# Attention heads scheduled in pairs: scores, softmax, probability transposes and value products regrouped, with the layernorm steps shifted by one

A Trainium2 kernel in raw Bass for eight cores, reviewed for correctness before it was run.

## The reference

~~~python
import numpy as np
import jax
import jax.numpy as jnp
def _softmax(x, axis=-1):
    return jax.nn.softmax(x, axis=axis)
def _gelu(x):
    return jax.nn.gelu(x, approximate=True)
def _silu(x):
    return jax.nn.silu(x)
def _sigmoid(x):
    return jax.nn.sigmoid(x)
def _layernorm(x, axis=-1, eps=1e-5):
    m = jnp.mean(x, axis=axis, keepdims=True)
    v = jnp.var(x, axis=axis, keepdims=True)
    return (x - m) / jnp.sqrt(v + eps)
def _scatter_add(tgt, idx, src, axis=0):
    return tgt.at[idx].add(src)
def _segment_sum(src, seg, n):
    return jax.ops.segment_sum(src, seg, n)
kernel_name = 'mk_seq_preln_d1_jaxref_1024_c8040d'
def setup_inputs(seed: int = 0):
    np.random.seed(seed)
    _w = jnp.asarray
    def _L0_attn_setup():
        import jax, jax.numpy as jnp
        import numpy as np
        HEAD = 8
        BLOCK = 64
        D_MODEL = 1024
        key = jax.random.key(seed)
        ks = jax.random.split(key, 9)
        d = D_MODEL
        s = 0.02
        return {'src': jax.random.normal(ks[0], (4, 4096, d), dtype=jnp.float32), 'Wq': jax.random.normal(ks[1], (d, d), dtype=jnp.float32) * s, 'bq': jax.random.normal(ks[2], (d,), dtype=jnp.float32) * s, 'Wk': jax.random.normal(ks[3], (d, d), dtype=jnp.float32) * s, 'bk': jax.random.normal(ks[4], (d,), dtype=jnp.float32) * s, 'Wv': jax.random.normal(ks[5], (d, d), dtype=jnp.float32) * s, 'bv': jax.random.normal(ks[6], (d,), dtype=jnp.float32) * s, 'Wo': jax.random.normal(ks[7], (d, d), dtype=jnp.float32) * s, 'bo': jax.random.normal(ks[8], (d,), dtype=jnp.float32) * s}
    _L0_attn_in = _L0_attn_setup()
    def _L0_ffn_setup():
        import jax, jax.numpy as jnp
        import numpy as np
        import math
        BETA = 0.9
        THRESHOLD = 1.0
        NUM_STEPS = 5
        ALPHA = 2.0
        @jax.custom_vjp
        def spike_fn(u):
            return (u > 0).astype(u.dtype)
        def _spike_fwd(u):
            return (spike_fn(u), u)
        def _spike_bwd(u, g):
            s = jnp.pi / 2.0 * ALPHA * u
            return (g * (ALPHA / 2.0) / (1.0 + s * s),)
        spike_fn.defvjp(_spike_fwd, _spike_bwd)
        key = jax.random.key(seed)
        k1, k2, k3 = jax.random.split(key, 3)
        n_embd = 1024
        x = jax.random.normal(k1, (4, 2048, n_embd), dtype=jnp.float32)
        W_fc = jax.random.normal(k2, (4 * n_embd, n_embd), dtype=jnp.float32) / math.sqrt(n_embd)
        W_proj = jax.random.normal(k3, (n_embd, 4 * n_embd), dtype=jnp.float32) / math.sqrt(4 * n_embd)
        return {'x': x, 'W_fc': W_fc, 'W_proj': W_proj}
    _L0_ffn_in = _L0_ffn_setup()
    _d = {
        "L0_attn_src": _L0_attn_in["src"],
        "L0_attn_Wq": _L0_attn_in["Wq"],
        "L0_attn_bq": _L0_attn_in["bq"],
        "L0_attn_Wk": _L0_attn_in["Wk"],
        "L0_attn_bk": _L0_attn_in["bk"],
        "L0_attn_Wv": _L0_attn_in["Wv"],
        "L0_attn_bv": _L0_attn_in["bv"],
        "L0_attn_Wo": _L0_attn_in["Wo"],
        "L0_attn_bo": _L0_attn_in["bo"],
        "L0_ffn_W_fc": _L0_ffn_in["W_fc"],
        "L0_ffn_W_proj": _L0_ffn_in["W_proj"],
    }
    _x0 = _d["L0_attn_src"]
    _d["L0_attn_src"] = jax.random.normal(jax.random.fold_in(jax.random.key(seed), 1), (8, 2048, 1024), dtype=_x0.dtype)
    del _x0
    return _d
def reference(L0_attn_src, L0_attn_Wq, L0_attn_bq, L0_attn_Wk, L0_attn_bk, L0_attn_Wv, L0_attn_bv, L0_attn_Wo, L0_attn_bo, L0_ffn_W_fc, L0_ffn_W_proj):
    def _L0_attn_ref(src, Wq, bq, Wk, bk, Wv, bv, Wo, bo):
        import jax, jax.numpy as jnp
        import numpy as np
        HEAD = 8
        BLOCK = 64
        D_MODEL = 1024
        B, S, D = src.shape
        H, bs = (HEAD, BLOCK)
        dk = D // H
        nb = S // bs
        q = (src @ Wq + bq).reshape(B, nb, bs, H, dk)
        k = (src @ Wk + bk).reshape(B, nb, bs, H, dk)
        v = (src @ Wv + bv).reshape(B, nb, bs, H, dk)
        scores = jnp.einsum('bnqhd,bnkhd->bhnqk', q, k) * dk ** (-0.5)
        probs = jax.nn.softmax(scores, axis=-1)
        out = jnp.einsum('bhnqk,bnkhd->bnqhd', probs, v).reshape(B, S, D)
        return out @ Wo + bo
    def _L0_ffn_ref(x, W_fc, W_proj):
        import jax, jax.numpy as jnp
        import numpy as np
        import math
        BETA = 0.9
        THRESHOLD = 1.0
        NUM_STEPS = 5
        ALPHA = 2.0
        @jax.custom_vjp
        def spike_fn(u):
            return (u > 0).astype(u.dtype)
        def _spike_fwd(u):
            return (spike_fn(u), u)
        def _spike_bwd(u, g):
            s = jnp.pi / 2.0 * ALPHA * u
            return (g * (ALPHA / 2.0) / (1.0 + s * s),)
        spike_fn.defvjp(_spike_fwd, _spike_bwd)
        h = jnp.square(jax.nn.relu(jnp.einsum('bsd,fd->bsf', x, W_fc)))
        y = jnp.einsum('bsf,df->bsd', h, W_proj)
        def step(mem, _):
            reset = jax.lax.stop_gradient(spike_fn(mem - THRESHOLD))
            mem_new = BETA * mem + y - reset * THRESHOLD
            spk = spike_fn(mem_new - THRESHOLD)
            return (mem_new, spk)
        mem0 = jnp.zeros_like(y)
        _, spks = jax.lax.scan(step, mem0, None, length=NUM_STEPS)
        return jnp.sum(spks, axis=0) / NUM_STEPS
    x = L0_attn_src
    x = x + _L0_attn_ref(_layernorm(x, axis=-1), L0_attn_Wq, L0_attn_bq, L0_attn_Wk, L0_attn_bk, L0_attn_Wv, L0_attn_bv, L0_attn_Wo, L0_attn_bo)
    x = x + _L0_ffn_ref(_layernorm(x, axis=-1), L0_ffn_W_fc, L0_ffn_W_proj)
    return x
~~~

## The kernel before

This version passed the check below.

~~~python
from contextlib import ExitStack
import numpy as np
import concourse.bass as bass
import concourse.mybir as mybir
from concourse.bass_utils import run_bass_kernel_spmd
F32 = mybir.dt.float32
BF16 = mybir.dt.bfloat16
ALU = mybir.AluOpType
AX = mybir.AxisListType
ACT = mybir.ActivationFunctionType
T = 2048
D = 1024
F = 4096
DKS = float(128 ** (-0.5))
EPS = 1e-5
BETA = 0.9
THRESHOLD = 1.0
NUM_STEPS = 5
def spikes(y):
    f = np.float32
    mem, total = f(0.0), 0
    for _ in range(NUM_STEPS):
        reset = f(THRESHOLD) if mem - f(THRESHOLD) > 0 else f(0.0)
        mem = f(f(f(BETA) * mem) + y) - reset
        total += bool(mem - f(THRESHOLD) > 0)
    return total
def spike_levels():
    levels = []
    for k in range(1, NUM_STEPS + 1):
        lo, hi = np.float32(0.0), np.float32(4.0)
        while np.nextafter(lo, hi) < hi:
            mid = np.float32((np.float64(lo) + np.float64(hi)) / 2)
            if spikes(mid) >= k:
                hi = mid
            else:
                lo = mid
        levels.append(float(lo))
    return levels
def qk_keys(p, heads=range(8)):
    return [(kind, p, h) for h in heads for kind in "qk"]
def v_keys(p):
    return [("v", p, tt, half) for half in range(2) for tt in range(4)]
EARLY_UP = 21
def block_keys(b):
    if b == -1:
        return qk_keys(0)
    if b == 0:
        return qk_keys(1, range(4)) + v_keys(0) + qk_keys(1, range(4, 8)) + v_keys(1)
    if b < 3:
        return qk_keys(b + 1) + v_keys(b + 1)
    return [("up", 0, fc) for fc in range(EARLY_UP)]
def turn_p_head(b, s):
    h = (s - (11 if b == 0 else 3)) // 2
    return h if b >= 0 and s % 2 == 1 and 0 <= h < 8 else None
def values_head(b, s):
    return turn_p_head(b, s - 3)
HALVED = 3
WARM, WARM_ASK, WARM_AGAIN = 30, 7, 6
def main_order():
    keys = []
    for b in range(-1, 4):
        keys += block_keys(b)
        if b >= 0:
            keys += [("o", b, tt, half) for tt in range(4) for half in range(2)]
    keys += [("up", 0, fc) for fc in range(EARLY_UP, 32)]
    for t in range(1, 4):
        keys += [("up", t, fc) for fc in range(32)]
    return {k: n for n, k in enumerate(keys)}
LN_STATS, LN_RSTD, LN_SCALE, LN_BLOCKS = 0, 1, 2, 3
def ln_unit(b, s, step):
    first, apart = {-1: (3, 3), 0: (14, 4)}.get(b, (2, 4))
    n, rest = divmod(s - first - step, apart)
    return 4 * (b + 2) + n if b <= 2 and rest == 0 and 0 <= n < 4 else None
def ln_turn(b, s):
    return ln_unit(b, s, 3) if b == -1 else None
BY_DMA = 8
LAST = [(2, 0, 512), (2, 512, 512), (3, 0, 512), (3, 512, 256), (3, 768, 256)]
def turn_order():
    keys = [("x", 0)]
    for b in range(-1, 4):
        for s in range(len(block_keys(b))):
            if (i := ln_turn(b, s)) is not None:
                keys.append(("x", i))
            if (h := turn_p_head(b, s)) is not None:
                keys.append(("pt", b, h))
    return {k: n for n, k in enumerate(keys)}
def build_nc():
    nc = bass.Bass("TRN2", target_bir_lowering=False)
    x_h = nc.dram_tensor("x", [T, D], F32, kind="ExternalInput").ap()
    wq_h = nc.dram_tensor("Wq", [8, 128, 1024], F32, kind="ExternalInput").ap()
    wk_h = nc.dram_tensor("Wk", [8, 128, 1024], F32, kind="ExternalInput").ap()
    wv_h = nc.dram_tensor("Wv", [2, 128, 4096], F32, kind="ExternalInput").ap()
    wo_h = nc.dram_tensor("Wo", [128, 8192], F32, kind="ExternalInput").ap()
    bias_h = nc.dram_tensor("bqkv", [128, 24], F32, kind="ExternalInput").ap()
    bo_h = nc.dram_tensor("bo", [D], F32, kind="ExternalInput").ap()
    w1_h = nc.dram_tensor("Wfc", [8, 128, 4096], F32, kind="ExternalInput").ap()
    w2_h = nc.dram_tensor("Wpr", [8, 128, 4096], F32, kind="ExternalInput").ap()
    out_h = nc.dram_tensor("out", [T, D], F32, kind="ExternalOutput").ap()
    x2_h = nc.dram_tensor("x2", [T, D], F32, kind="Internal").ap()
    ctx = ExitStack()
    e = ctx.enter_context
    base = (nc.sbuf_base + 63) // 64 * 64
    def at(name, offset, cols, dtype):
        return nc.alloc_sbuf_tensor_at(name, [128, cols], dtype, offset=base + offset)
    W1A, WQ, WK, WV, WO = 0, 49152, 65536, 81920, 98304
    WORK = 114688
    wq_sb = at("wq_sb", WQ, 8192, BF16)
    wk_sb = at("wk_sb", WK, 8192, BF16)
    wv_sb = at("wv_sb", WV, 8192, BF16)
    wo_sb = at("wo_sb", WO, 8192, BF16)
    xnt = [at(f"xnt_{i}", WORK + 8192 * i, 4096, BF16) for i in range(2)]
    q_sb = at("q_sb", WORK + 16384, 4096, BF16)
    k_sb = at("k_sb", WORK + 24576, 4096, BF16)
    V_AT, ATTN_AT = WORK + 32768, WORK + 40960
    v_sb = at("v_sb", V_AT, 4096, BF16)
    attn_sb = at("attn_sb", ATTN_AT, 4096, BF16)
    p_sb = [at(f"p_sb_{i}", WORK + 57344 + 512 * i, 256, BF16) for i in range(8)]
    bo_sb = at("bo_sb", WORK + 61440, 1024, F32)
    h_sb = [at(f"h_sb_{i}", WORK + 1024 * i, 512, BF16) for i in range(32)]
    xn2t = at("xn2t", WORK + 49152, 4096, BF16)
    blk = [at("blk_0", W1A + 32768, 4096, BF16), at("blk_1", WORK, 4096, BF16),
           at("blk_2", WORK + 57344, 4096, BF16)]
    w1_at = [W1A + 8192 * i for i in range(6)] + [WQ, WQ + 8192]
    w2_at = [WK, WK + 8192, WV, WV + 8192, V_AT, ATTN_AT, WO, WO + 8192]
    w1_sb = [at(f"w1_sb_{i}", a, 4096, BF16) for i, a in enumerate(w1_at)]
    w2_sb = [at(f"w2_sb_{i}", a, 4096, BF16) for i, a in enumerate(w2_at)]
    xs = [at(f"xs_{i}", W1A + 32768 + 4096 * i, 1024, F32) for i in range(4)]
    xl = [at(f"xl_{i}", WORK + 65536 + 4096 * i, 1024, F32) for i in range(2)]
    xr = [at(f"xr_{i}", WORK + 73728 + 4096 * i, 1024, F32) for i in range(4)]
    xn = [at(f"xn_{i}", WORK + 90112 + 2048 * i, 1024, BF16) for i in range(2)]
    e_sb = [at(f"e_sb_{i}", WORK + 94208 + 1024 * i, 256, F32) for i in range(2)]
    pt_sb = [at(f"pt_sb_{i}", WORK + 96256 + 512 * i, 256, BF16) for i in range(2)]
    acc_sb = at("acc_sb", WORK + 94208, 1024, BF16)
    SMALL = WORK + 97280
    ident = at("ident", SMALL, 128, BF16)
    bias_sb = at("bias_sb", SMALL + 256, 24, F32)
    bqs_sb = at("bqs_sb", SMALL + 352, 8, F32)
    eps_sb = at("eps_sb", SMALL + 384, 1, F32)
    stat = [at(f"stat_{i}", SMALL + 416 + 64 * i, 12, F32) for i in range(2)]
    mv = [at(f"mv_{i}", SMALL + 544 + 32 * i, 2, F32) for i in range(2)]
    lnv = [at(f"lnv_{i}", SMALL + 608 + 32 * i, 1, F32) for i in range(2)]
    rstd = [at(f"rstd_{i}", SMALL + 672 + 32 * i, 1, F32) for i in range(2)]
    nmax = at("nmax", SMALL + 736, 4, F32)
    ssum = at("ssum", SMALL + 768, 4, F32)
    rsum = at("rsum", SMALL + 800, 4, F32)
    table_sb = at("table_sb", SMALL + 832, 1, F32)
    ps_m = [e(nc.psum_tensor(f"ps_m{i}", [128, 512], F32)) for i in range(3)]
    ps_t = e(nc.psum_tensor("ps_t", [128, 1024], BF16))
    ps_y = [e(nc.psum_tensor(f"ps_y{i}", [128, 1024], F32)) for i in range(2)]
    ps_s = [ps_y[0][:, 0:512], ps_y[0][:, 512:1024]]
    ps_v = ps_y[1]
    ps_x = [None] + [y.bitcast(BF16) for y in (ps_y[0][:, 512:1024], ps_v[:, 0:512], ps_v[:, 512:1024])]
    def sem(name):
        return e(nc.semaphore(name))
    ld_xr = [sem(f"ld_xr{i}") for i in range(4)]
    ld_xs = [sem(f"ld_xs{i}") for i in range(4)]
    ld_xl = [sem(f"ld_xl{i}") for i in range(2)]
    ld_bias, ld_bo, ld_wo = sem("ld_bias"), sem("ld_bo"), sem("ld_wo")
    ld_wq = [sem(f"ld_wq{i}") for i in range(8)]
    ld_wk = [sem(f"ld_wk{i}") for i in range(8)]
    ld_wv = [sem(f"ld_wv{i}") for i in range(2)]
    ld_w1 = [sem(f"ld_w1{i}") for i in range(8)]
    ld_w2 = [sem(f"ld_w2{i}") for i in range(8)]
    st_x2 = [sem(f"st_x2{i}") for i in range(4)]
    st_out = [sem(f"st_out{i}") for i in range(4)]
    st_last = sem("st_last")
    full_m = [sem(f"full_m{i}") for i in range(3)]
    free_m = [sem(f"free_m{i}") for i in range(3)]
    full_t, free_t = sem("full_t"), sem("free_t")
    full_x, free_x = sem("full_x"), sem("free_x")
    ve_blk = sem("ve_blk")
    ld_turn = [sem(f"ld_turn{i}") for i in range(2)]
    full_s, free_s = sem("full_s"), sem("free_s")
    full_v, free_v = sem("full_v"), sem("free_v")
    full_y, free_y = sem("full_y"), sem("free_y")
    ac_ln, ac_rstd, ac_exp = sem("ac_ln"), sem("ac_rstd"), sem("ac_exp")
    ve_var, ve_xn, ve_p, ve_sq = sem("ve_var"), sem("ve_xn"), sem("ve_p"), sem("ve_sq")
    ve_bqs, ve_eps, ve_out = sem("ve_bqs"), sem("ve_eps"), sem("ve_out")
    ve_c = sem("ve_c")
    gp_id, ve_zero, pe_warm = sem("gp_id"), sem("ve_zero"), sem("pe_warm")
    main_no = main_order()
    turn_no = turn_order()
    levels = spike_levels()
    def bank(key):
        return ps_m[main_no[key] % 3]
    def filled(key):
        return full_m[main_no[key] % 3], main_no[key] // 3 + 1
    def emptied(key):
        return free_m[main_no[key] % 3], main_no[key] // 3 + 1
    def last_bank(piece):
        tt, first, n = piece
        return ps_m[0][:, 0:n] if piece == LAST[-1] else ps_y[tt % 2][:, first:first + n]
    def ln_source(i):
        if i < 4:
            return xr[i], (ld_xr[i], 16)
        if i < 8:
            return xs[i - 4], (ld_xs[i - 4], 16)
        return xl[i % 2], (ld_xl[i % 2], 64 * ((i - 8) // 2 + 1))
    def turned(i):
        return (full_x, i) if 1 <= i <= 3 else (full_t, turn_no[("x", i)] + 1)
    def turned_copied(i):
        return (free_x, i) if 1 <= i <= 3 else (free_t, turn_no[("x", i)] + 1)
    def turn_bank(i):
        return ps_x[i] if 1 <= i <= 3 else ps_t[:]
    def ln_tile(n):
        return xnt[n % 2] if n < 4 else xn2t
    def tokens(turned_tile, c, first, n):
        return turned_tile[:].rearrange("p (i c t) -> p i c t", i=4, c=8)[:, first:first + n, c, :]
    def tile_turned(n):
        if n < 2:
            return turned_copied(4 * n + 3)
        return ld_turn[n % 2], 256 * (n // 2)
    def blocks_of(n):
        return blk[0 if n < 4 else 1 if n == 4 else 2]
    def tensor_program(E):
        def turn_free(key):
            if turn_no[key] > 0:
                E.wait_ge(free_t, turn_no[key])
        def turn_x(i):
            E.wait_ge(ve_xn, i + 1)
            if i == 0:
                E.wait_ge(gp_id, 2)
            if i == 0 or i > 3:
                turn_free(("x", i))
            for c in range(8):
                m = E.transpose(turn_bank(i)[:, c * 128:(c + 1) * 128],
                                xn[i % 2][:, c * 128:(c + 1) * 128], ident[:])
            m.then_inc(turned(i)[0], 1)
        def main_free(key):
            if main_no[key] >= 3:
                E.wait_ge(free_m[main_no[key] % 3], main_no[key] // 3)
        def q_or_k(key):
            kind, p, h = key
            w_sb, loaded = (wq_sb, ld_wq) if kind == "q" else (wk_sb, ld_wk)
            if h == 0 and kind == "q":
                E.wait_ge(*tile_turned(p))
            if p == 0:
                E.wait_ge(loaded[h], 16)
            main_free(key)
            for c in range(8):
                k0 = h * 1024 + c * 128
                m = E.matmul(bank(key)[:], w_sb[:, k0:k0 + 128], tokens(xnt[p % 2], c, 0, 4),
                             start=(c == 0), stop=(c == 7))
            m.then_inc(filled(key)[0], 1)
        def q_or_k_half(key, half):
            kind, _, h = key
            w_sb, loaded = (wq_sb, ld_wq) if kind == "q" else (wk_sb, ld_wk)
            if half == 0:
                E.wait_ge(loaded[h], 16)
            if key == ("q", 0, 0):
                E.wait_ge(*turned_copied(2 * half))
                E.wait_ge(*turned_copied(2 * half + 1))
            for c in range(8):
                k0 = h * 1024 + c * 128
                m = E.matmul(bank(key)[:, half * 256:(half + 1) * 256], w_sb[:, k0:k0 + 128],
                             tokens(xnt[0], c, 2 * half, 2), start=(c == 0), stop=(c == 7))
            return m
        def v_group(key):
            _, p, tt, half = key
            if p == 0:
                E.wait_ge(ld_wv[half], 16)
            main_free(key)
            for c in range(8):
                k0 = half * 4096 + c * 512
                m = E.matmul(bank(key)[:],
                             xnt[p % 2][:, tt * 1024 + c * 128:tt * 1024 + (c + 1) * 128],
                             wv_sb[:, k0:k0 + 512], start=(c == 0), stop=(c == 7))
            m.then_inc(filled(key)[0], 1)
        def o_group(key):
            _, p, tt, half = key
            if tt == 0 and half == 0:
                E.wait_ge(free_v, 8 * p + 8)
                if p == 0:
                    E.wait_ge(ld_wo, 16 * 8)
            main_free(key)
            for h in range(8):
                k0 = h * 1024 + half * 512
                m = E.matmul(bank(key)[:], attn_sb[:, h * 512 + tt * 128:h * 512 + (tt + 1) * 128],
                             wo_sb[:, k0:k0 + 512], start=(h == 0), stop=(h == 7))
            m.then_inc(filled(key)[0], 1)
        def up_group(key):
            _, t, fc = key
            if fc == 0:
                E.wait_ge(*tile_turned(4 + t))
            if t == 0 and fc % 4 == 0:
                E.wait_ge(ld_w1[fc // 4], 16 * 4)
            main_free(key)
            for c in range(8):
                k0 = (fc % 4) * 1024 + c * 128
                m = E.matmul(bank(key)[:], w1_sb[fc // 4][:, k0:k0 + 128],
                             tokens(xn2t, c, 0, 4),
                             start=(c == 0), stop=(c == 7))
            m.then_inc(filled(key)[0], 1)
        def main(key):
            if key[0] in "qk":
                q_or_k(key)
            elif key[0] == "v":
                v_group(key)
            elif key[0] == "o":
                o_group(key)
            else:
                up_group(key)
        def scores(p, h):
            n = 8 * p + h
            E.wait_ge(*emptied(("q", p, h)))
            E.wait_ge(*emptied(("k", p, h)))
            if n >= 2:
                E.wait_ge(free_s, n - 1)
            for bl in range(8):
                m = E.matmul(
                    ps_s[n % 2][(bl // 4) * 64:(bl // 4) * 64 + 64,
                                (bl % 4) * 64:(bl % 4) * 64 + 64],
                    q_sb[:, h * 512 + bl * 64:h * 512 + (bl + 1) * 64],
                    k_sb[:, h * 512 + bl * 64:h * 512 + (bl + 1) * 64],
                    start=True, stop=True)
            m.then_inc(full_s, 1)
        def turn_p(p, h):
            E.wait_ge(ve_p, 8 * p + h + 1)
            turn_free(("pt", p, h))
            for i in range(2):
                m = E.transpose(ps_t[:, i * 128:(i + 1) * 128],
                                p_sb[h][:, i * 128:(i + 1) * 128], ident[:])
            m.then_inc(full_t, 1)
        def values(p, h):
            n = 8 * p + h
            E.wait_ge(free_t, turn_no[("pt", p, h)] + 1)
            if h % 4 == 0:
                E.wait_ge(*emptied(("v", p, 3, h // 4)))
            if n > 0:
                E.wait_ge(free_v, n)
            for bl in range(8):
                kb = (bl % 2) * 64
                p0 = (bl % 4) // 2 * 128 + (bl // 4) * 64
                o0 = (bl % 2) * 512 + (bl // 2) * 64
                v0 = (bl // 2) * 1024 + h * 128
                m = E.matmul(ps_v[:, o0:o0 + 64], v_sb[kb:kb + 64, v0:v0 + 128],
                             pt_sb[h % 2][kb:kb + 64, p0:p0 + 64], start=True, stop=True)
            m.then_inc(full_v, 1)
        def y_free(t, tt):
            n = 4 * t + tt
            if n == 0:
                E.wait_ge(free_s, 32)
            elif n == 1:
                E.wait_ge(free_v, 32)
            else:
                E.wait_ge(free_y, n - 1)
        def down_step(out, t, tt, fc, first, n):
            if tt == 0 and first == 0:
                E.wait_ge(ve_sq, 32 * t + fc + 1)
                if t == 0 and fc % 4 == 0:
                    E.wait_ge(ld_w2[fc // 4], 16 * 4 if fc < 16 else 16)
            k0 = (fc % 4) * 1024 + first
            return E.matmul(out,
                            h_sb[fc][:, tt * 128:(tt + 1) * 128],
                            w2_sb[fc // 4][:, k0:k0 + n], start=(fc == 0), stop=(fc == 31))
        E.wait_ge(ve_zero, 1)
        for i in range(WARM):
            m = E.matmul(ps_m[2][:], attn_sb[:, 0:128], attn_sb[:, 0:512], start=True, stop=True)
            if i == WARM_ASK:
                m.then_inc(pe_warm, 1)
        turn_x(0)
        turn_x(1)
        for _ in range(WARM_AGAIN):
            E.matmul(ps_m[2][:], attn_sb[:, 0:128], attn_sb[:, 0:512], start=True, stop=True)
        for s, key in enumerate(block_keys(-1)[:HALVED]):
            q_or_k_half(key, 0)
            if s < 2:
                turn_x(2 + s)
        for b in range(-1, 4):
            for s, key in enumerate(block_keys(b)):
                if (i := ln_turn(b, s)) is not None:
                    turn_x(i)
                if b >= 0 and s % 2 == 0 and s < 16:
                    scores(b, s // 2)
                if (h := turn_p_head(b, s)) is not None:
                    turn_p(b, h)
                if (h := values_head(b, s)) is not None:
                    values(b, h)
                if b == -1 and s < HALVED:
                    q_or_k_half(key, 1).then_inc(filled(key)[0], 1)
                else:
                    main(key)
            if b >= 0:
                for tt in range(4):
                    for half in range(2):
                        main(("o", b, tt, half))
        for fc in range(EARLY_UP, 32):
            main(("up", 0, fc))
        for t in range(4):
            if t > 0:
                for fc in range(32):
                    main(("up", t, fc))
            for tt in range(4):
                y_free(t, tt)
                if t == 3 and tt >= 2:
                    for piece in (piece for piece in LAST if piece[0] == tt):
                        if piece == LAST[-1]:
                            E.wait_ge(free_m[0], sum(n % 3 == 0 for n in main_no.values()))
                        for fc in range(32):
                            m = down_step(last_bank(piece), t, tt, fc, *piece[1:])
                        m.then_inc(full_y, 1)
                    continue
                for fc in range(32):
                    for half in range(2):
                        m = down_step(ps_y[tt % 2][:, half * 512:(half + 1) * 512],
                                      t, tt, fc, half * 512, 512)
                m.then_inc(full_y, 1)
    def scalar_program(E):
        def ln_rstd(i):
            E.wait_ge(ve_var, i + 1)
            E.activation(lnv[i % 2][:], mv[i % 2][:, 1:2], ACT.Ln,
                         bias=eps_sb[:, 0:1]).then_inc(ac_ln, 1)
            E.wait_ge(ac_ln, i + 1)
            E.activation(rstd[i % 2][:], lnv[i % 2][:], ACT.Exp, scale=-0.5).then_inc(ac_rstd, 1)
        def turn_copy(i):
            E.wait_ge(*turned(i))
            E.copy(ln_tile(i // 4)[:, i % 4 * 1024:(i % 4 + 1) * 1024],
                   turn_bank(i)).then_inc(turned_copied(i)[0], 1)
        def main(key):
            E.wait_ge(*filled(key))
            if key[0] == "q":
                h = key[2]
                if key == ("q", 0, 0):
                    E.wait_ge(ve_bqs, 1)
                    E.wait_ge(ld_bias, 16)
                m = E.activation(q_sb[:, h * 512:(h + 1) * 512], bank(key)[:], ACT.Identity,
                                 bias=bqs_sb[:, h:h + 1], scale=DKS)
            elif key[0] == "k":
                h = key[2]
                m = E.activation(k_sb[:, h * 512:(h + 1) * 512], bank(key)[:], ACT.Identity,
                                 bias=bias_sb[:, 8 + h:9 + h])
            else:
                m = E.activation(h_sb[key[2]][:], bank(key)[:], ACT.Relu)
            m.then_inc(emptied(key)[0], 1)
        def exps(p, h):
            n = 8 * p + h
            E.wait_ge(free_s, n + 1)
            E.activation(e_sb[n % 2][:], e_sb[n % 2][:], ACT.Exp).then_inc(ac_exp, 1)
        def store_x2(p, tt):
            for half in range(2):
                E.wait_ge(*emptied(("o", p, tt, half)))
            j = 4 * p + tt
            E.dma_start(out=x2_h[j * 128:(j + 1) * 128, :], in_=xr[tt][:]).then_inc(st_x2[tt], 16)
        def value_copy(p, h):
            E.wait_ge(full_v, 8 * p + h + 1)
            src = bass.AP(ps_v[:].tensor, 0, [[1024, 128], [512, 2], [64, 4], [1, 64]])
            dst = bass.AP(attn_sb[:].tensor, h * 512, [[4096, 128], [64, 2], [128, 4], [1, 64]])
            E.activation(dst, src, ACT.Identity,
                         bias=bias_sb[:, 16 + h:17 + h]).then_inc(free_v, 1)
        E.dma_start(out=bias_sb[:], in_=bias_h).then_inc(ld_bias, 16)
        E.wait_ge(ve_eps, 1)
        E.activation(table_sb[:], eps_sb[:], ACT.Ln)
        ln_rstd(0)
        ln_rstd(1)
        turn_copy(0)
        turn_copy(1)
        ln_rstd(2)
        ln_rstd(3)
        turn_copy(2)
        turn_copy(3)
        for b in range(-1, 4):
            for s, key in enumerate(block_keys(b)):
                if (i := ln_turn(b, s)) is not None:
                    turn_copy(i)
                if (h := values_head(b, s)) is not None:
                    value_copy(b, h)
                if b == -1 and (i := ln_unit(b, s, LN_RSTD)) is not None:
                    ln_rstd(i)
                if key[0] != "v":
                    main(key)
                if b >= 0 and s % 2 == 0 and s < 16:
                    exps(b, s // 2)
                if b >= 0 and (i := ln_unit(b, s, LN_RSTD)) is not None:
                    ln_rstd(i)
            if b >= 0:
                for tt in range(4):
                    store_x2(b, tt)
        for fc in range(EARLY_UP, 32):
            main(("up", 0, fc))
        for t in range(4):
            if t > 0:
                for fc in range(32):
                    main(("up", t, fc))
            if t < 3:
                i = 20 + 4 * t
                for j in range(4):
                    ln_rstd(i + j)
    def vector_program(E):
        steps = 0
        def chained(instruction):
            nonlocal steps
            steps += 1
            instruction.then_inc(ve_c, 1)
            return steps
        def ln_stats(i):
            src, loaded = ln_source(i)
            E.wait_ge(*loaded)
            chained(E.bn_stats(stat[i % 2][:, 0:6], src[:, 0:512]))
            n = chained(E.bn_stats(stat[i % 2][:, 6:12], src[:, 512:1024]))
            E.wait_ge(ve_c, n)
            E.bn_aggr(mv[i % 2][:], stat[i % 2][:]).then_inc(ve_var, 1)
        def ln_scale(i):
            src, _ = ln_source(i)
            E.wait_ge(ac_rstd, i + 1)
            if 2 <= i < BY_DMA + 2:
                E.wait_ge(*turned(i - 2))
            elif i >= BY_DMA + 2:
                E.wait_ge(ve_blk, i - 2 - BY_DMA + 1)
            E.tensor_scalar(xn[i % 2][:], src[:], mv[i % 2][:, 0:1], rstd[i % 2][:, 0:1],
                            ALU.subtract, ALU.mult).then_inc(ve_xn, 1)
        def ln_blocks(i):
            n, u = divmod(i, 4)
            if u == 0 and n in (3, 6, 7):
                E.wait_ge(*tile_turned(n - 1))
            E.wait_ge(ve_xn, i + 1)
            dst = blocks_of(n)[:].rearrange("p (a c u t) -> p c a u t", a=4, c=8, u=4)
            E.transpose(dst[:, :, :, u, :],
                        xn[i % 2][:].rearrange("p (c a t) -> p c a t", c=8, a=4)).then_inc(ve_blk, 1)
        def softmax_shift(p, h):
            n = 8 * p + h
            s4 = ps_s[n % 2][:, 0:256].rearrange("p (g k) -> p g k", g=4)
            E.wait_ge(full_s, n + 1)
            c = chained(E.tensor_reduce(nmax[:], s4, AX.X, ALU.max, negate=True))
            E.wait_ge(ve_c, c)
            E.tensor_tensor(e_sb[n % 2][:].rearrange("p (g k) -> p g k", g=4), s4,
                            nmax[:].unsqueeze(2).broadcast_to([128, 4, 64]),
                            ALU.add).then_inc(free_s, 1)
        def softmax_scale(p, h):
            n = 8 * p + h
            e4 = e_sb[n % 2][:].rearrange("p (g k) -> p g k", g=4)
            E.wait_ge(ac_exp, n + 1)
            c = chained(E.tensor_reduce(ssum[:], e4, AX.X, ALU.add))
            E.wait_ge(ve_c, c)
            c = chained(E.reciprocal(rsum[:], ssum[:]))
            E.wait_ge(ve_c, c)
            E.tensor_tensor(p_sb[h][:].rearrange("p (g k) -> p g k", g=4), e4,
                            rsum[:].unsqueeze(2).broadcast_to([128, 4, 64]),
                            ALU.mult).then_inc(ve_p, 1)
        def p_copy(p, h):
            E.wait_ge(full_t, turn_no[("pt", p, h)] + 1)
            E.tensor_copy(pt_sb[h % 2][:], ps_t[:, 0:256]).then_inc(free_t, 1)
        def v_copy(key):
            _, p, tt, half = key
            E.wait_ge(*filled(key))
            v0 = tt * 1024 + half * 512
            E.tensor_copy(v_sb[:, v0:v0 + 512], bank(key)[:]).then_inc(emptied(key)[0], 1)
        def add_bo(p, tt):
            E.wait_ge(ld_xr[tt], 16 * (p + 1))
            if p == 0 and tt == 0:
                E.wait_ge(ld_bo, 16)
            return chained(E.tensor_tensor(xr[tt][:], xr[tt][:], bo_sb[:], ALU.add))
        def o_add(p, tt, added):
            E.wait_ge(ve_c, added)
            for half in range(2):
                key = ("o", p, tt, half)
                hs = slice(half * 512, (half + 1) * 512)
                E.wait_ge(*filled(key))
                E.tensor_tensor(xr[tt][:, hs], bank(key)[:], xr[tt][:, hs],
                                ALU.add).then_inc(emptied(key)[0], 1)
        def square(t, fc):
            E.wait_ge(*emptied(("up", t, fc)))
            E.tensor_tensor(h_sb[fc][:], h_sb[fc][:], h_sb[fc][:], ALU.mult).then_inc(ve_sq, 1)
        def spike_count(y, acc, x, before, last):
            if before > 0:
                E.wait_ge(ve_out, before)
            c = chained(E.tensor_single_scalar(acc, y, levels[0], ALU.is_gt))
            for level in levels[1:]:
                E.wait_ge(ve_c, c)
                m = E.scalar_tensor_tensor(acc, y, level, acc, ALU.is_gt, ALU.add)
                if level != levels[-1]:
                    c = chained(m)
            m.then_inc(free_y, 1)
            E.wait_ge(free_y, last)
            E.scalar_tensor_tensor(x, acc, 1.0 / NUM_STEPS, x, ALU.mult,
                                   ALU.add).then_inc(ve_out, 1)
        def outputs(t, tt):
            n = 4 * t + tt
            E.wait_ge(full_y, n + 1)
            E.wait_ge(ld_xr[tt], 16 * (5 + t))
            spike_count(ps_y[tt % 2][:], acc_sb[:], xr[tt][:], n, n + 1)
        E.memset(eps_sb[:], EPS).then_inc(ve_eps, 1)
        E.memset(attn_sb[:, 0:512], 0.0).then_inc(ve_zero, 1)
        ln_stats(0)
        ln_stats(1)
        ln_scale(0)
        ln_scale(1)
        ln_stats(2)
        ln_stats(3)
        ln_scale(2)
        ln_scale(3)
        E.wait_ge(ld_bias, 16)
        E.tensor_single_scalar(bqs_sb[:], bias_sb[:, 0:8], DKS, ALU.mult).then_inc(ve_bqs, 1)
        for b in range(-1, 4):
            keys = block_keys(b)
            added = {}
            for s, key in enumerate(keys):
                if b >= 0 and s % 2 == 0 and s < 16:
                    softmax_shift(b, s // 2)
                if (h := turn_p_head(b, s)) is not None:
                    p_copy(b, h)
                if b >= 0 and s % 2 == 1 and s < 16:
                    softmax_scale(b, s // 2)
                if (i := ln_unit(b, s, LN_SCALE)) is not None:
                    ln_scale(i)
                if b >= 0 and (i := ln_unit(b, s, LN_BLOCKS)) is not None:
                    ln_blocks(i)
                if (i := ln_unit(b, s, LN_STATS)) is not None:
                    ln_stats(i)
                if key[0] == "v":
                    v_copy(key)
                if b == 3 and s > 0:
                    square(0, s - 1)
                if b >= 0 and s >= len(keys) - 4:
                    tt = s - (len(keys) - 4)
                    added[tt] = add_bo(b, tt)
            if b == 3:
                square(0, EARLY_UP - 1)
            if b >= 0:
                for tt in range(4):
                    o_add(b, tt, added[tt])
        for fc in range(EARLY_UP, 32):
            square(0, fc)
        for t in range(4):
            if t > 0:
                outputs(t - 1, 3)
                for fc in range(32):
                    square(t, fc)
            if t < 3:
                i = 20 + 4 * t
                ln_stats(i)
                ln_stats(i + 1)
                for j in (i, i + 1):
                    ln_scale(j)
                    ln_blocks(j)
                ln_stats(i + 2)
                outputs(t, 0)
                ln_scale(i + 2)
                ln_blocks(i + 2)
                ln_stats(i + 3)
                ln_scale(i + 3)
                ln_blocks(i + 3)
            else:
                outputs(t, 0)
            outputs(t, 1)
            if t < 3:
                outputs(t, 2)
        for n, (tt, first, cols) in enumerate(LAST):
            cs = slice(first, first + cols)
            E.wait_ge(full_y, 15 + n)
            E.wait_ge(ld_xr[tt], 16 * 8)
            spike_count(last_bank((tt, first, cols)), acc_sb[:, cs], xr[tt][:, cs],
                        max(14, 13 + n if n < 4 else 16), 15 + n)
    def gpsimd_program(E):
        def w_load(dst, src, done):
            E.dma_start(out=dst, in_=src).then_inc(done, 16)
        def store_out(t, tt):
            j = 4 * t + tt
            E.wait_ge(ve_out, j + 1)
            E.dma_start(out=out_h[j * 128:(j + 1) * 128, :], in_=xr[tt][:]).then_inc(st_out[tt], 16)
        def w_pieces(dst, src, done):
            for j in range(src.shape[1] // 1024):
                w_load(dst[:, j * 1024:(j + 1) * 1024], src[:, j * 1024:(j + 1) * 1024], done)
        def w1_load(i):
            w_pieces(w1_sb[i], w1_h[i], ld_w1[i])
        def w2_load(i):
            if i < 4:
                w_pieces(w2_sb[i], w2_h[i], ld_w2[i])
            else:
                w_load(w2_sb[i][:], w2_h[i], ld_w2[i])
        E.iota(ident[:], [[1, 128]], base=0, channel_multiplier=-1,
               allow_small_or_imprecise_dtypes=True).then_inc(gp_id, 1)
        E.wait_ge(gp_id, 1)
        E.tensor_single_scalar(ident[:], ident[:], 0.0, ALU.is_equal).then_inc(gp_id, 1)
        E.wait_ge(pe_warm, 1)
        for h in range(8):
            hs = slice(h * 1024, (h + 1) * 1024)
            if h >= 2:
                E.wait_ge(ld_wq[h - 2], 16)
            w_load(wq_sb[:, hs], wq_h[h], ld_wq[h])
            if h >= 2:
                E.wait_ge(ld_wk[h - 2], 16)
            w_load(wk_sb[:, hs], wk_h[h], ld_wk[h])
        for half in range(2):
            E.wait_ge(ld_wk[6 + half], 16)
            w_load(wv_sb[:, half * 4096:(half + 1) * 4096], wv_h[half], ld_wv[half])
        E.wait_ge(*filled(("v", 0, 0, 0)))
        w_pieces(wo_sb, wo_h, ld_wo)
        E.wait_ge(*filled(("q", 1, 4)))
        w1_load(0)
        E.wait_ge(*filled(("v", 1, 0, 0)))
        w1_load(1)
        E.wait_ge(*filled(("q", 2, 0)))
        w1_load(5)
        E.wait_ge(*filled(("q", 2, 4)))
        w1_load(2)
        E.wait_ge(*filled(("v", 2, 0, 0)))
        w1_load(3)
        E.wait_ge(*tile_turned(3))
        w1_load(4)
        E.wait_ge(*filled(("q", 3, 7)))
        w1_load(6)
        w1_load(7)
        E.wait_ge(*filled(("k", 3, 7)))
        w2_load(0)
        w2_load(1)
        E.wait_ge(*filled(("v", 3, 3, 1)))
        w2_load(2)
        w2_load(3)
        E.wait_ge(full_v, 32)
        w2_load(4)
        E.wait_ge(*filled(("o", 3, 3, 1)))
        w2_load(5)
        w2_load(6)
        w2_load(7)
        for t in range(3):
            for tt in range(4):
                store_out(t, tt)
    def sync_program(E):
        def rows(src, j):
            return src[j * 128:(j + 1) * 128, :]
        def xl_load(i):
            n, u = divmod(i, 4)
            if i >= 10:
                E.wait_ge(ve_xn, i - 1)
            src = (x_h if n < 4 else x2_h)[n % 4 * 512:(n % 4 + 1) * 512, :]
            if n >= 4:
                for tt in range(4):
                    E.wait_ge(st_x2[tt], 16 * (n - 3))
            for g in range(4):
                r = 128 * g + 32 * u
                E.dma_start(out=xl[i % 2][32 * g:32 * g + 32, :],
                            in_=src[r:r + 32, :]).then_inc(ld_xl[i % 2], 16)
        def xr_load(k, tt):
            src = rows(x_h, 4 * k + tt) if k < 4 else rows(x2_h, 4 * (k - 4) + tt)
            if 0 < k < 5:
                E.wait_ge(st_x2[tt], 16 * k)
            elif k > 4:
                E.wait_ge(st_out[tt], 16 * (k - 4))
            E.dma_start(out=xr[tt][:], in_=src).then_inc(ld_xr[tt], 16)
        def turn_tile(n):
            E.wait_ge(ve_blk, 4 * n + 4 - BY_DMA)
            if n < 4:
                E.wait_ge(*filled(("v", n - 2, 3, 1)))
            elif n > 4:
                E.wait_ge(*filled(("up", n - 5, 31)))
            dst = ln_tile(n)
            for i in range(4):
                for a in range(4):
                    E.dma_start(out=dst[32 * a:32 * a + 32, i * 1024:(i + 1) * 1024],
                                in_=blocks_of(n)[32 * i:32 * i + 32, a * 1024:(a + 1) * 1024]
                                ).then_inc(ld_turn[n % 2], 16)
        for tt in range(4):
            xr_load(0, tt)
        for i in range(4):
            E.wait_ge(ld_wk[i], 16)
            E.dma_start(out=xs[i][:], in_=rows(x_h, 4 + i)).then_inc(ld_xs[i], 16)
        E.wait_ge(ld_wv[1], 16)
        E.dma_start(out=bo_sb[:], in_=bass.AP(bo_h.tensor, 0, [[0, 128], [1, 1024]])).then_inc(ld_bo, 16)
        xl_load(8)
        xl_load(9)
        for b in range(3):
            for i in (4 * b + 10, 4 * b + 11):
                xl_load(i)
            if b > 0:
                for tt in range(4):
                    xr_load(b, tt)
            for i in (4 * b + 12, 4 * b + 13):
                xl_load(i)
            turn_tile(b + 2)
        for tt in range(4):
            xr_load(3, tt)
        for t in range(4):
            if 0 < t < 3:
                for i in (4 * t + 20, 4 * t + 21):
                    xl_load(i)
            for tt in range(4):
                xr_load(4 + t, tt)
            if t < 3:
                for i in (4 * t + 22, 4 * t + 23):
                    xl_load(i)
                turn_tile(5 + t)
        for tt in range(2):
            E.wait_ge(ve_out, 13 + tt)
            E.dma_start(out=rows(out_h, 12 + tt), in_=xr[tt][:]).then_inc(st_last, 16)
        for n, (tt, first, cols) in enumerate(LAST):
            cs = slice(first, first + cols)
            E.wait_ge(ve_out, 15 + n)
            E.dma_start(out=rows(out_h, 12 + tt)[:, cs], in_=xr[tt][:, cs]).then_inc(st_last, 16)
        for tt in range(4):
            E.wait_ge(st_out[tt], 16 * 3)
        E.wait_ge(st_last, 16 * 7)
    with nc.Block() as block:
        @block.tensor
        def _(E):
            tensor_program(E)
        @block.vector
        def _(E):
            vector_program(E)
        @block.scalar
        def _(E):
            scalar_program(E)
        @block.gpsimd
        def _(E):
            gpsimd_program(E)
        @block.sync
        def _(E):
            sync_program(E)
    ctx.close()
    return nc
_NC_CACHE = None
def get_nc():
    global _NC_CACHE
    if _NC_CACHE is None:
        _NC_CACHE = build_nc()
    return _NC_CACHE
def kernel(L0_attn_src, L0_attn_Wq, L0_attn_bq, L0_attn_Wk, L0_attn_bk,
           L0_attn_Wv, L0_attn_bv, L0_attn_Wo, L0_attn_bo,
           L0_ffn_W_fc, L0_ffn_W_proj):
    nc = get_nc()
    def f32(a):
        return np.asarray(a, dtype=np.float32)
    def whole(a):
        return np.ascontiguousarray(a)
    x = f32(L0_attn_src)
    def by_head(w):
        return whole(f32(w).reshape(8, 128, 8, 128).transpose(2, 1, 0, 3).reshape(8, 128, 1024))
    wv = f32(L0_attn_Wv).reshape(8, 128, 2, 512).transpose(2, 1, 0, 3).reshape(2, 128, 4096)
    wo = f32(L0_attn_Wo).reshape(8, 128, 1024).transpose(1, 0, 2).reshape(128, 8192)
    bias = np.stack([f32(b).reshape(8, 128) for b in (L0_attn_bq, L0_attn_bk, L0_attn_bv)])
    w1 = f32(L0_ffn_W_fc).reshape(8, 4, 128, 8, 128).transpose(0, 4, 1, 3, 2).reshape(8, 128, 4096)
    w2 = f32(L0_ffn_W_proj).reshape(1024, 8, 4, 128).transpose(1, 3, 2, 0).reshape(8, 128, 4096)
    common = {
        "Wq": by_head(L0_attn_Wq),
        "Wk": by_head(L0_attn_Wk),
        "Wv": whole(wv),
        "Wo": whole(wo),
        "bqkv": whole(bias.transpose(2, 0, 1).reshape(128, 24)),
        "bo": whole(f32(L0_attn_bo)),
        "Wfc": whole(w1),
        "Wpr": whole(w2),
    }
    in_maps = [dict(common, x=whole(x[c])) for c in range(8)]
    res = run_bass_kernel_spmd(nc, in_maps, core_ids=list(range(8)))
    return np.stack([res.results[c]["out"] for c in range(8)], axis=0)
~~~

## The change

The change handles attention heads two at a time. TensorE issues the scores of two heads together, transposes both heads' probabilities into one PSUM bank, and VectorE evacuates them with a single 512-column copy. The value products of both heads then run as one group into separate column halves of `ps_v`, signalled by one increment of two. This cuts the number of switches between small and large matmuls and the number of cross-engine handshakes, and the layernorm units move one step to fit the new rhythm.

~~~diff
--- before.py
+++ after.py
@@ -48,13 +48,15 @@
         return qk_keys(1, range(4)) + v_keys(0) + qk_keys(1, range(4, 8)) + v_keys(1)
     if b < 3:
         return qk_keys(b + 1) + v_keys(b + 1)
     return [("up", 0, fc) for fc in range(EARLY_UP)]
-def turn_p_head(b, s):
-    h = (s - (11 if b == 0 else 3)) // 2
-    return h if b >= 0 and s % 2 == 1 and 0 <= h < 8 else None
-def values_head(b, s):
-    return turn_p_head(b, s - 3)
+def scores_pair(b, s):
+    return (s // 2, s // 2 + 1) if b >= 0 and s % 4 == 0 and s < 16 else None
+def turn_p_pair(b, s):
+    j, rest = divmod(s - (13 if b == 0 else 5), 4)
+    return (2 * j, 2 * j + 1) if b >= 0 and rest == 0 and 0 <= j < 4 else None
+def values_pair(b, s):
+    return turn_p_pair(b, s - 3)
 HALVED = 3
 WARM, WARM_ASK, WARM_AGAIN = 30, 7, 6
 def main_order():
     keys = []
@@ -67,9 +69,9 @@
         keys += [("up", t, fc) for fc in range(32)]
     return {k: n for n, k in enumerate(keys)}
 LN_STATS, LN_RSTD, LN_SCALE, LN_BLOCKS = 0, 1, 2, 3
 def ln_unit(b, s, step):
-    first, apart = {-1: (3, 3), 0: (14, 4)}.get(b, (2, 4))
+    first, apart = {-1: (3, 3), 0: (15, 4)}.get(b, (3, 4))
     n, rest = divmod(s - first - step, apart)
     return 4 * (b + 2) + n if b <= 2 and rest == 0 and 0 <= n < 4 else None
 def ln_turn(b, s):
     return ln_unit(b, s, 3) if b == -1 else None
@@ -80,10 +82,10 @@
     for b in range(-1, 4):
         for s in range(len(block_keys(b))):
             if (i := ln_turn(b, s)) is not None:
                 keys.append(("x", i))
-            if (h := turn_p_head(b, s)) is not None:
-                keys.append(("pt", b, h))
+            if (pair := turn_p_pair(b, s)) is not None:
+                keys.append(("pt", b, pair))
     return {k: n for n, k in enumerate(keys)}
 def build_nc():
     nc = bass.Bass("TRN2", target_bir_lowering=False)
     x_h = nc.dram_tensor("x", [T, D], F32, kind="ExternalInput").ap()
@@ -128,9 +130,9 @@
     xl = [at(f"xl_{i}", WORK + 65536 + 4096 * i, 1024, F32) for i in range(2)]
     xr = [at(f"xr_{i}", WORK + 73728 + 4096 * i, 1024, F32) for i in range(4)]
     xn = [at(f"xn_{i}", WORK + 90112 + 2048 * i, 1024, BF16) for i in range(2)]
     e_sb = [at(f"e_sb_{i}", WORK + 94208 + 1024 * i, 256, F32) for i in range(2)]
-    pt_sb = [at(f"pt_sb_{i}", WORK + 96256 + 512 * i, 256, BF16) for i in range(2)]
+    pt_sb = at("pt_sb", WORK + 96256, 512, BF16)
     acc_sb = at("acc_sb", WORK + 94208, 1024, BF16)
     SMALL = WORK + 97280
     ident = at("ident", SMALL, 128, BF16)
     bias_sb = at("bias_sb", SMALL + 256, 24, F32)
@@ -313,30 +315,32 @@
                     q_sb[:, h * 512 + bl * 64:h * 512 + (bl + 1) * 64],
                     k_sb[:, h * 512 + bl * 64:h * 512 + (bl + 1) * 64],
                     start=True, stop=True)
             m.then_inc(full_s, 1)
-        def turn_p(p, h):
-            E.wait_ge(ve_p, 8 * p + h + 1)
-            turn_free(("pt", p, h))
-            for i in range(2):
-                m = E.transpose(ps_t[:, i * 128:(i + 1) * 128],
-                                p_sb[h][:, i * 128:(i + 1) * 128], ident[:])
+        def turn_p(p, pair):
+            E.wait_ge(ve_p, 8 * p + pair[1] + 1)
+            turn_free(("pt", p, pair))
+            for h in pair:
+                for i in range(2):
+                    t0 = (h % 2) * 256 + i * 128
+                    m = E.transpose(ps_t[:, t0:t0 + 128], p_sb[h][:, i * 128:(i + 1) * 128], ident[:])
             m.then_inc(full_t, 1)
-        def values(p, h):
-            n = 8 * p + h
-            E.wait_ge(free_t, turn_no[("pt", p, h)] + 1)
-            if h % 4 == 0:
-                E.wait_ge(*emptied(("v", p, 3, h // 4)))
+        def values(p, pair):
+            n = 8 * p + pair[0]
+            E.wait_ge(free_t, turn_no[("pt", p, pair)] + 1)
+            if pair[0] % 4 == 0:
+                E.wait_ge(*emptied(("v", p, 3, pair[0] // 4)))
             if n > 0:
                 E.wait_ge(free_v, n)
-            for bl in range(8):
-                kb = (bl % 2) * 64
-                p0 = (bl % 4) // 2 * 128 + (bl // 4) * 64
-                o0 = (bl % 2) * 512 + (bl // 2) * 64
-                v0 = (bl // 2) * 1024 + h * 128
-                m = E.matmul(ps_v[:, o0:o0 + 64], v_sb[kb:kb + 64, v0:v0 + 128],
-                             pt_sb[h % 2][kb:kb + 64, p0:p0 + 64], start=True, stop=True)
-            m.then_inc(full_v, 1)
+            for h in pair:
+                for bl in range(8):
+                    kb = (bl % 2) * 64
+                    p0 = (h % 2) * 256 + (bl % 4) // 2 * 128 + (bl // 4) * 64
+                    o0 = (bl % 2) * 512 + (h % 2) * 256 + (bl // 2) * 64
+                    v0 = (bl // 2) * 1024 + h * 128
+                    m = E.matmul(ps_v[:, o0:o0 + 64], v_sb[kb:kb + 64, v0:v0 + 128],
+                                 pt_sb[kb:kb + 64, p0:p0 + 64], start=True, stop=True)
+            m.then_inc(full_v, 2)
         def y_free(t, tt):
             n = 4 * t + tt
             if n == 0:
                 E.wait_ge(free_s, 32)
@@ -369,14 +373,15 @@
         for b in range(-1, 4):
             for s, key in enumerate(block_keys(b)):
                 if (i := ln_turn(b, s)) is not None:
                     turn_x(i)
-                if b >= 0 and s % 2 == 0 and s < 16:
-                    scores(b, s // 2)
-                if (h := turn_p_head(b, s)) is not None:
-                    turn_p(b, h)
-                if (h := values_head(b, s)) is not None:
-                    values(b, h)
+                if (pair := scores_pair(b, s)) is not None:
+                    for h in pair:
+                        scores(b, h)
+                if (pair := turn_p_pair(b, s)) is not None:
+                    turn_p(b, pair)
+                if (pair := values_pair(b, s)) is not None:
+                    values(b, pair)
                 if b == -1 and s < HALVED:
                     q_or_k_half(key, 1).then_inc(filled(key)[0], 1)
                 else:
                     main(key)
@@ -442,9 +447,9 @@
             j = 4 * p + tt
             E.dma_start(out=x2_h[j * 128:(j + 1) * 128, :], in_=xr[tt][:]).then_inc(st_x2[tt], 16)
         def value_copy(p, h):
             E.wait_ge(full_v, 8 * p + h + 1)
-            src = bass.AP(ps_v[:].tensor, 0, [[1024, 128], [512, 2], [64, 4], [1, 64]])
+            src = bass.AP(ps_v[:].tensor, (h % 2) * 256, [[1024, 128], [512, 2], [64, 4], [1, 64]])
             dst = bass.AP(attn_sb[:].tensor, h * 512, [[4096, 128], [64, 2], [128, 4], [1, 64]])
             E.activation(dst, src, ACT.Identity,
                          bias=bias_sb[:, 16 + h:17 + h]).then_inc(free_v, 1)
         E.dma_start(out=bias_sb[:], in_=bias_h).then_inc(ld_bias, 16)
@@ -461,16 +466,18 @@
         for b in range(-1, 4):
             for s, key in enumerate(block_keys(b)):
                 if (i := ln_turn(b, s)) is not None:
                     turn_copy(i)
-                if (h := values_head(b, s)) is not None:
-                    value_copy(b, h)
+                if (pair := values_pair(b, s)) is not None:
+                    for h in pair:
+                        value_copy(b, h)
                 if b == -1 and (i := ln_unit(b, s, LN_RSTD)) is not None:
                     ln_rstd(i)
                 if key[0] != "v":
                     main(key)
-                if b >= 0 and s % 2 == 0 and s < 16:
-                    exps(b, s // 2)
+                if (pair := scores_pair(b, s)) is not None:
+                    for h in pair:
+                        exps(b, h)
                 if b >= 0 and (i := ln_unit(b, s, LN_RSTD)) is not None:
                     ln_rstd(i)
             if b >= 0:
                 for tt in range(4):
@@ -535,11 +542,11 @@
             E.wait_ge(ve_c, c)
             E.tensor_tensor(p_sb[h][:].rearrange("p (g k) -> p g k", g=4), e4,
                             rsum[:].unsqueeze(2).broadcast_to([128, 4, 64]),
                             ALU.mult).then_inc(ve_p, 1)
-        def p_copy(p, h):
-            E.wait_ge(full_t, turn_no[("pt", p, h)] + 1)
-            E.tensor_copy(pt_sb[h % 2][:], ps_t[:, 0:256]).then_inc(free_t, 1)
+        def p_copy(p, pair):
+            E.wait_ge(full_t, turn_no[("pt", p, pair)] + 1)
+            E.tensor_copy(pt_sb[:], ps_t[:, 0:512]).then_inc(free_t, 1)
         def v_copy(key):
             _, p, tt, half = key
             E.wait_ge(*filled(key))
             v0 = tt * 1024 + half * 512
@@ -593,20 +600,22 @@
         for b in range(-1, 4):
             keys = block_keys(b)
             added = {}
             for s, key in enumerate(keys):
-                if b >= 0 and s % 2 == 0 and s < 16:
-                    softmax_shift(b, s // 2)
-                if (h := turn_p_head(b, s)) is not None:
-                    p_copy(b, h)
-                if b >= 0 and s % 2 == 1 and s < 16:
-                    softmax_scale(b, s // 2)
+                if (pair := scores_pair(b, s)) is not None:
+                    for h in pair:
+                        softmax_shift(b, h)
+                if (pair := turn_p_pair(b, s)) is not None:
+                    p_copy(b, pair)
                 if (i := ln_unit(b, s, LN_SCALE)) is not None:
                     ln_scale(i)
                 if b >= 0 and (i := ln_unit(b, s, LN_BLOCKS)) is not None:
                     ln_blocks(i)
                 if (i := ln_unit(b, s, LN_STATS)) is not None:
                     ln_stats(i)
+                for step in (1, 2):
+                    if s >= step and (pair := scores_pair(b, s - step)) is not None:
+                        softmax_scale(b, pair[step - 1])
                 if key[0] == "v":
                     v_copy(key)
                 if b == 3 and s > 0:
                     square(0, s - 1)
~~~

## The check

The check is the build for the chip, then a run in the instruction-level simulator with its race detector on. The run must end, and the outputs must be finite and agree with the reference within bounds. The ways it can end:

A. it passes
B. a data race: two accesses to the same memory (SBUF, PSUM or DRAM) that nothing orders, a PSUM bank conflict among them
C. a semaphore race: a wait that different increments can meet, or an increment or clear that is not ordered with a wait and can change what the wait sees
D. deadlock or hang: instructions wait on each other for ever, whether the build finds the cycle, the simulator stops, or the run times out
E. NaN or inf turns up in an output or on the way
F. wrong values: finite, but they differ from the reference by more than the check allows
G. a read of memory that was never written or still holds another tile's data, or an access out of bounds
H. the build refuses the kernel: no space, an operand or instruction that the hardware rules do not allow, or a check of the builder such as low-precision accumulation
I. the chip stops the program with an error

## The review, before the run

**Schedule.** Scores pairs run at s=0,4,8,12. `turn_p_pair` gives s=5,9,13,17 (13,17,21,25 in block 0), and values follow three steps later. The latest steps are 20 of 21 in block 3 and 28 of 32 in block 0, so every pair is emitted. Layernorm blocks end at s=30 (block 0) and s=18 (blocks 1 and 2), inside their blocks.

**q_sb, k_sb.** `scores(b, h)` comes no later than s=2h. It therefore precedes the matmul group whose evacuation overwrites head h. In block 3, `h_sb[16]` first covers `q_sb` at s=16, after the last scores at s=12. Safe.

**v_sb.** Values run at s=8,12,16,20. The next pass's half 0 starts at s=16 and half 1 at s=20, and values precede `main(key)` within a step. Block 0 has the same fit at 24 and 28. Tight but ordered by `filled`.

**pt_sb, now a single buffer.** `values` of pair j is at 4j+8 and `turn_p` of pair j+1 at 4j+9. `p_copy` waits for that later turn through `full_t`, so the previous reads are over. The 1024 bytes end exactly at SMALL.

**ps_t and ps_v layout.** `t0`, `p0`, `o0` and the `(h % 2) * 256` source offset agree. The largest `o0` end is 512+256+192+64=1024. All 512 copied columns are written by four transposes. `values` waits for every earlier `free_v`.

**Counts.** `full_v` rises by 2 sixteen times, giving 32. Both `8 * p + h + 1` waits and the `full_v, 32` wait are met. `free_v`, `free_s` and `ve_p` still reach 32. `full_t` and `free_t` use the new `turn_no` on all engines. `then_inc(full_v, 2)` is the only compute increment other than 1. The Trainium skill's "Trainium Kernel Development and Optimization" lists compute increments as 1, so a small build risk remains.

**Deadlock.** `turn_p` at 4j+5 needs the softmax scales at 4j+1 and 4j+2. Those need `exps` at 4j, which needs the shifts at 4j. Each wait points to an earlier step, or to an earlier place in the same step. The second score of a pair needs `free_s` only from the preceding pair. No cycle found.

**e_sb, ssum, rsum.** The next write of each follows a `ve_c` wait on a VectorE instruction later than its last reader, or the reader itself. Safe.

**nmax: least trust.** There is one `nmax` tile of four columns. `softmax_shift` writes it with `tensor_reduce`, waits on `ve_c`, then reads it in the `tensor_tensor` that increments `free_s`.

Before the change, `softmax_scale(n)` stood between shift n and shift n+1. Its `E.wait_ge(ac_exp, n + 1)` carried the completion of that reading `tensor_tensor` back to VectorE, through `free_s` and ScalarE's `exps`.

Now `for h in pair: softmax_shift(b, h)` issues both shifts back to back. Between the read of `nmax` for n and its overwrite for n+1 stands only `E.wait_ge(full_s, n + 1)`, with n the second head. TensorE raised that after a scores group which waited for `free_s >= n - 1`, meaning up to two heads back. For n=1 it waited for no `free_s` at all.

So the wait does not prove that the first shift's `tensor_tensor` has finished. `ve_c` does not help either, because the last `ve_c` increment waited for comes before that reader. The write after read rests on VectorE program order alone, in all 16 pairs.

On VectorE the kernel does not rely on bare order elsewhere. `spike_count` waits on `ve_out` before rewriting `acc`, and `ln_scale` waits on `ve_blk` before rewriting `xn`. Both are same-engine write-after-read waits. The Trainium skill's "VectorE: DVE Perf Modes" says the drain does not make a same-engine read-after-write safe. For the reverse direction values would probably come out right, but a detector that asks for a completion edge will report it. A second `nmax`, or a `free_s` wait before the reduce, would close it.

**Numerics.** Arithmetic and dtypes are unchanged.

Chances: A 0.37, B 0.50, C 0.02, D 0.03, E 0.01, F 0.02, G 0.01, H 0.03, I 0.01.

Forecast: B

## The result

The version failed with a data race.

~~~text
RaceCondition: Single-core race (core 0)
WRITE(nmax_142) without proper synchronization with prior op READ(nmax_142) which is DVE instruction #37, but this WRITE is only synchronized with DVE instructions through #36.
Prior Instruction I-4657 : DVE TensorTensor out=[dt.float32@e_sb_0_126_set:[[256, 128], [1, 256]]] in=[dt.float32@ps_y0_set:[[1024, 128], [1, 256]], dt.float32@nmax_142_set:[[4, 128], [1, 4], [0, 64]]] op=AluOpType.add  update:S[free_s]++1
Current Instruction I-4659 : DVE TensorReduce out=[dt.float32@nmax_142_set:[[4, 128], [1, 4]]] in=[dt.float32@ps_y0_set+512:[[1024, 128], [64, 4], [1, 64]]] op=AluOpType.max axis=AxisListType.X negate=True  update:S[ve_c]++1
~~~

## Why

The fault is a write after read on `nmax` with no completion wait between the two accesses. The body of `softmax_shift` is unchanged. What changed is the code that calls it.

There is one four-column `nmax`. For head n, `softmax_shift` does three things:
- It writes `nmax` with `tensor_reduce`, which increments `ve_c`.
- It waits for that increment.
- It reads `nmax` in the `tensor_tensor` that increments `free_s`.

The reader therefore signals through `free_s`, not through `ve_c`.

The tool's numbers can be counted out, leaving waits aside. Before the loop VectorE issues 2 memsets, four `ln_stats` of 3 instructions, four `ln_scale` and the `bqs_sb` product, which makes 19. Block -1 adds four `ln_stats` (12) and four `ln_scale` (4), which makes 35. Block 0, s=0 then issues the reduce of head 0 as #36 and its `tensor_tensor` as #37.

The new loop is:

`for h in pair:`
`softmax_shift(b, h)`

It goes straight on to head 1, whose reduce rewrites `nmax`. The operands agree with this count: #37 reads `ps_y0` at offset 0, and the current reduce reads `ps_y0` at +512, which is `ps_s[1]`.

VectorE has passed two relevant waits by then. `E.wait_ge(ve_c, c)` proves #36 and nothing later. `E.wait_ge(full_s, n + 1)`, with n=1, proves that TensorE finished the scores of head 1. `scores` waits on `free_s` only `if n >= 2`, so that proves nothing about #37. This gives "only synchronized with DVE instructions through #36".

The same gap exists in all 16 pairs. For odd n above 1, `scores` waits for `free_s` to reach n-1, which covers heads 0 to n-2. The read at risk belongs to head n-1. Between pairs the gap closes: the two `softmax_scale` calls wait on `ac_exp`, and `exps` raised it after waiting on `free_s`.

Before the change, `softmax_scale` of head n stood between the shifts of heads n and n+1. Its `E.wait_ge(ac_exp, n + 1)` carried the completion of the `nmax` reader back to VectorE through ScalarE. Pairing removed that hidden order.

No repair is shown. A small one is a line in `softmax_shift` before the reduce: `if n > 0: E.wait_ge(free_s, n)` (not run). `free_s` is raised once per head by that reader, so a value of n means the reads of heads 0 to n-1 are complete. The producers stand earlier in the same queue, so this adds no cycle. It would cure this race, because it orders the two accesses themselves.

Two `nmax` tiles indexed by n % 2 would also do (not run). A tile would then be rewritten two heads later, after the `ac_exp` waits in the earlier pair's `softmax_scale` calls. By size, two 16-byte halves of one eight-column tile fit at SMALL+736, below `ssum` at +768.

The paired transposes, the single `pt_sb`, the `ps_v` column halves, the increment of 2 on `full_v` and the shifted layernorm steps have nothing to do with this message. The message shows one race, so the evidence does not settle whether a repaired version would pass the rest of the check.

## On a chip

Harm on a chip is not shown. The Trainium skill's page "VectorE: DVE Perf Modes" measures stale data for an unsynchronised read after write on this engine and says its drain is no data-visibility fence, but it reports no case of this write after read. With VectorE's queue strictly in order, the later reduce may well never overtake the earlier read, so only the checker's objection is established.

## The review in hindsight

The review named the cause and chose the right letter. The deciding step was to ask what had ordered the two `nmax` accesses before the change: "Before the change, `softmax_scale(n)` stood between shift n and shift n+1." It then tested each remaining wait with numbers. It noted that for n=1 TensorE "waited for no `free_s` at all" and that the `ve_c` wait does not cover the reader here. The tool reports exactly that pair of instructions.

The one soft point is the weight. It left 0.37 on a pass although it had found that the order "rests on VectorE program order alone". The code already pointed to the answer. The kernel pays for same-engine waits of this kind, such as `ve_out` before rewriting `acc`, and the message confirms that program order on VectorE did not count as synchronisation for this pair of accesses. The build risk it kept for `full_v` did not show: the run got past the build.

## What to carry to other kernels

When calls are regrouped or batched, list every single-buffered scratch tile they share and find which wait used to order its last read before its next write. That wait may sit in a different function that used to run between the two calls, even on a round trip through another engine. Check which semaphore the last reader increments, because a wait on another semaphore of the same engine proves at most the instructions up to that increment. Under this race detector, program order on VectorE alone did not order a write after a read.
